# A change to a kernel

A Trainium2 kernel in raw Bass. Each change is traced through the code before it is run; then its result is given, and at the end why.

## The inputs

From the reference program:

~~~python
kernel_name = 'mk_decoder_postln_d2_seqx_r4_0fb831'
~~~

The reference program's inputs, by name, type and shape:

~~~text
x: float32 [8, 256, 256]
ctx_1024: float32 [8, 256, 256]
L0_attn_Wq: float32 [256, 256]
L0_attn_Wk: float32 [256, 256]
L0_attn_Wv: float32 [256, 256]
L0_attn_Wo: float32 [256, 256]
L0_attn_bo: float32 [256]
L0_attn_ln_g: float32 [256]
L0_attn_ln_b: float32 [256]
L0_attn_q_gamma: float32 [64]
L0_attn_k_gamma: float32 [64]
L0_xattn_wq_w: float32 [256, 1024]
L0_xattn_wq_b: float32 [1024]
L0_xattn_wk_w: float32 [256, 1024]
L0_xattn_wk_b: float32 [1024]
L0_xattn_wv_w: float32 [256, 1024]
L0_xattn_wv_b: float32 [1024]
L0_xattn_mk: float32 [1, 128, 1024]
L0_xattn_mv: float32 [1, 128, 1024]
L0_xattn_wo_w: float32 [1024, 256]
L0_xattn_wo_b: float32 [256]
L0_ffn_gamma: float32 [256]
L0_ffn_beta: float32 [256]
L0_ffn_Wr: float32 [256, 8]
L0_ffn_br: float32 [8]
L0_ffn_W1: float32 [8, 256, 1024]
L0_ffn_b1: float32 [8, 1024]
L0_ffn_W2: float32 [8, 1024, 256]
L0_ffn_b2: float32 [8, 256]
L1_attn_A_log: float32 [256, 16]
L1_attn_D: float32 [256]
L1_attn_dt_proj_w: float32 [256, 64]
L1_attn_dt_proj_b: float32 [256]
L1_attn_x_proj_w: float32 [64, 256]
L1_attn_B_proj_w: float32 [16, 256]
L1_attn_C_proj_w: float32 [16, 256]
L1_xattn_Wq: float32 [256, 256]
L1_xattn_bq: float32 [256]
L1_xattn_Wk: float32 [256, 256]
L1_xattn_bk: float32 [256]
L1_xattn_Wv: float32 [256, 256]
L1_xattn_bv: float32 [256]
L1_xattn_Wo: float32 [256, 256]
L1_xattn_bo: float32 [256]
L1_ffn_Wg: float32 [256, 8]
L1_ffn_Wu: float32 [8, 256, 512]
L1_ffn_Wd: float32 [8, 512, 256]
L1_ffn_W1: float32 [256, 512]
L1_ffn_W2: float32 [512, 256]
~~~

## The kernel

This version passes the check below. Parts that the changes do not touch are left out, as marked.

~~~python
import concourse.bass as bass
from concourse import mybir
from contextlib import ExitStack
ALU = mybir.AluOpType
ACT = mybir.ActivationFunctionType
AX = mybir.AxisListType
TOP_K = 2
SLOTS = 256
LN_EPS = 1e-5
RMS_EPS = 1e-8
SCALE = 64 ** -0.5
DT_MIN, DT_MAX = 0.001, 0.1
def attention_layers(nc, sems, x_in, ctx_in, x, empty, w):
    fp32, fp32r = mybir.dt.float32, mybir.dt.float32r
    B, S, D = x_in.shape
    HX, MEM = 16, w["mvx"].shape[0]
    P0, PX = 2, HX // 2
    ND, KD = S // 128, D // 128
# ... lines 19 to 28 left out
    with ctx:
        def sb(n, shape, dt=fp32):
            return ctx.enter_context(nc.sbuf_tensor(f"a_{n}", shape, dt))
# ... lines 32 to 34 left out
        def pair_of(n, shape):
            return [sb(n + part, shape, fp32r) for part in ("_high", "_low")]
# ... lines 37 to 79 left out
        mv = {n: sb(f"mv_{n}", [128, ND, 2]) for n in ("x", "x1", "xo")}
# ... lines 81 to 84 left out
        ps = [ctx.enter_context(nc.psum_tensor(f"a_ps{n}", [128, 512], fp32)) for n in range(8)]
        ps_s, PT_BANK, LAST_PT_BANK = ps[0:3], 3, 4
        rows = lambda b: x[:, ND * b:ND * b + ND, :]
        tok = lambda s: slice(s * 128, s * 128 + 128)
# ... lines 89 to 93 left out
        pt_bank = lambda n: ps[PT_BANK if n < NS // 2 else PT_BANK + n % 2]
# ... lines 95 to 99 left out
            return (v - lag) // 4 if v >= lag and (v - lag) % 4 == 0 and (v - lag) // 4 < UNITS // 4 else None
        JOBS_AT = {}
        def put(v, kind, b, part=0, parts=1):
            if 0 <= b < B:
                JOBS_AT.setdefault(v, []).append((kind, b, part, parts))
        for t in range(-3, B + 3):
# ... lines 106 to 114 stand in the diff
            v = NS + UX * i
            for at, kind, b in ((0, "k6", i), (1, "k7", i), (2, "q3", i), (11, "q4", i), (16, "q5", i), (16, "ctxT", i + 1), (17, "q6", i),
                                (18, "q7", i), (19 if i >= 0 else 17, "x1T", i + 1), (19, "k0", i + 1), (20, "k1", i + 1), (21, "k2", i + 1), (22, "k3", i + 1),
                                (23, "k4", i + 1), (24, "q0", i + 1), (29, "q1", i + 1), (30, "k5", i + 1), (31, "q2", i + 1)):
                put(v + at, kind, b)
            for p in range(PX):
                put(v + 3 + p, "ox", i - 1, p, PX)
            for s in range(ND):
                for part in range(KD):
                    put(v + 12 + 2 * s + part, f"v{s}1", i, part, KD)
# ... lines 125 to 131 stand in the diff
        for v in range(FIRST, END):
            m = pair_at(v, V_LAG)
            for kind, b, part, parts in JOBS_AT.get(v, []) + ([("pv", m, 0, 1)] if m is not None else []):
                if part == 0:
                    if kind in FIXED and v <= SHARED_TO:
                        bank = FIXED[kind]
# ... lines 138 to 146 left out
                if part == parts - 1 and kind != "pv":
# ... lines 148 to 151 left out
        LAST_IN_PT_BANK = max(b for kind, b in BANK if kind == "pv" and BANK[kind, b] == LAST_PT_BANK)
        CHUNKS = [("wo0", 0, 2)] + [("wk", c, 5 + 3 * c) for c in range(4)] + [("mk", c, 16 + 2 * c) for c in range(2)] \
            + [("wv", c, 20 + 3 * c) for c in range(4)] + [("wq", c, 34 + 3 * c) for c in range(4)] + [("wox", c, NS + 18 + 2 * c) for c in range(4)]
        CHUNK_AT = {v: (n, name, c) for n, (name, c, v) in enumerate(CHUNKS)}
        SPLIT_DONE = {name: n + 1 for n, (name, c, v) in enumerate(CHUNKS)}
# ... lines 157 to 183 left out
        def wait_drained(eng, job):
            kind, b = job
            if kind == "pv":
                eng.wait_ge(o_split, b + 1)
            elif kind == "xnT":
                eng.wait_ge(high, HIGH[job] + 1)
            elif kind in ("qk0", "qk1"):
                eng.wait_ge(qk_normed, 2 * b + int(kind[2]) + 1)
            elif kind in ("qkT0", "qkT1"):
                eng.wait_ge(qk_low, 2 * b + int(kind[3]) + 1)
            elif kind == "vs":
                eng.wait_ge(vs_ready, b + 1)
            elif kind == "oself":
# ... lines 197 to 219 left out
        with nc.Block() as block:
# ... lines 221 to 254 left out
            def _(pool):
# ... lines 256 to 265 left out
                def take_root(name, b):
                    pool.wait_ge(ln_var[name], b + 1)
                    nc.gpsimd.tensor_scalar(root[name][:], mv[name][:, :, 1], LN_EPS, None, ALU.add).then_inc(ln_eps[name], 1)
                    pool.wait_ge(ln_eps[name], b + 1)
                    nc.gpsimd.tensor_tensor(root[name][:], root[name][:], minus_half[:], ALU.pow).then_inc(ln_root[name], 1)
                def low_rows(b):
                    pool.wait_ge(high, HIGH["xnT", b] + 1)
                    nc.gpsimd.tensor_tensor(xT[1][:], xnf[:], xT[0][:], ALU.subtract).then_inc(xT_low, 1)
                def add_bias(b, bias, done):
                    nc.gpsimd.tensor_tensor(rows(b), rows(b), bias[:].unsqueeze(1).to_broadcast([128, ND, D]), ALU.add).then_inc(done, 1)
                for v in range(FIRST, END):
# ... lines 277 to 281 left out
                    if r == 4 and 0 <= t + 3 < B:
                        take_root("x", t + 3)
                    if r == 5 and 0 <= t - 2 < B:
                        take_root("x1", t - 2)
# ... lines 286 to 294 left out
                    if r == 13 and 0 <= i - 1 < B:
                        take_root("xo", i - 1)
                    if v - 1 in CHUNK_AT:
                        n, name, c = CHUNK_AT[v - 1]
                        pool.wait_ge(w_high, n + 1)
                        nc.gpsimd.tensor_tensor(chunk_of(name, c, split[name][1]), chunk_of(name, c, staged[name]),
                                                chunk_of(name, c, split[name][0]), ALU.subtract).then_inc(w_low, 1)
            @block.scalar
            def _(act):
                nc.scalar.preload_act_table_set("natural_log_exp_and_others")
                def job(kind, b):
                    act.wait_ge(job_raw, NUMBER[kind, b] + 1)
                    return ps[BANK[kind, b]]
                def drain(kind, b):
                    bank = job(kind, b)
                    if (kind, b) == ("qkT0", 0):
                        act.wait_ge(s_scaled, 1)
                    if kind == "xnT":
# ... lines 313 to 320 left out
                    elif kind in ("qk0", "qk1"):
                        nc.scalar.activation(sq[:, int(kind[2]), :], bank[:], ACT.Square).then_inc(squared, 1)
                    elif kind in ("qkT0", "qkT1"):
                        for n, dst in enumerate((qself, kself)):
# ... lines 325 to 327 left out
                    elif kind == "vs":
# ... lines 329 to 360 left out
                for v in range(FIRST, END):
# ... lines 362 to 368 left out
                    if m is not None:
                        act.wait_ge(o_raw, m + 1)
                        dst = oTs[0][:, m % P0, :] if m < SELF_PAIRS else oT[0][:, m % PX, :]
                        nc.scalar.copy(dst, ps[BANK["pv", m]][:, 0:S]).then_inc(o_high, 1)
# ... lines 373 to 386 left out
            def _(dve):
                def job(kind, b):
                    dve.wait_ge(job_raw, NUMBER[kind, b] + 1)
                    return ps[BANK[kind, b]]
                def first_reader(kind, b):
                    bank = job(kind, b)
                    if kind == "oself":
# ... lines 394 to 398 left out
                    else:
                        s, half = int(kind[1]), int(kind[2])
                        of = slice(half * 512, half * 512 + 512)
                        nc.vector.tensor_tensor(vx[:, s, of], bank[:], bvx[:, of], ALU.add).then_inc(vx_ready, 1)
                def low_part(kind, b):
                    dve.wait_ge(high, HIGH[kind, b] + 1)
                    bank = ps[BANK[kind, b]]
                    if kind in ("qkT0", "qkT1"):
                        of = tok(int(kind[3]))
                        for n, dst in enumerate((qself, kself)):
                            last = nc.vector.scalar_tensor_tensor(dst[1][:, b % 2, :, of], bank[:, 256 * n:256 * n + 256].rearrange("p (m s) -> p m s", m=P0),
                                                                  qkg[:, n:n + 1], dst[0][:, b % 2, :, of], ALU.mult, ALU.subtract)
                        last.then_inc(qk_low, 1)
                    elif kind == "ctxT":
                        nc.vector.tensor_tensor(cT[1][:], by_kd(bank[:]), cT[0][:], ALU.subtract).then_inc(c_low, 1)
                    elif kind == "x1T":
                        nc.vector.tensor_tensor(xT[1][:], by_kd(bank[:]), xT[0][:], ALU.subtract).then_inc(x1_low, 1)
                    elif kind[0] == "k":
                        p = int(kind[1])
                        nc.vector.scalar_tensor_tensor(ks[1][:, p, 0:S], bank[:, 0:S], bkx[:, p:p + 1], ks[0][:, p, 0:S], ALU.add, ALU.subtract).then_inc(k_low, 1)
                    else:
                        p = int(kind[1])
                        nc.vector.scalar_tensor_tensor(qs[1][:, p % Q_RING, :], bank[:, 0:S], bqx[:, p:p + 1], qs[0][:, p % Q_RING, :],
                                                       ALU.add, ALU.subtract).then_inc(q_low, 1)
                def norm_stats(name, b):
                    for s in range(ND):
                        last = nc.vector.bn_stats(st[name][:, s, :], x[:, ND * b + s, :])
                    last.then_inc(ln_stats[name], 1)
                def norm_aggr(name, b):
                    dve.wait_ge(ln_stats[name], b + 1)
                    for s in range(ND):
                        last = nc.vector.bn_aggr(mv[name][:, s, :], st[name][:, s, :])
                    last.then_inc(ln_var[name], 1)
                def normalise(name, b, dst):
                    dve.wait_ge(ln_root[name], b + 1)
                    for s in range(ND):
                        last = nc.vector.tensor_scalar(dst[:, s, :], x[:, ND * b + s, :], mv[name][:, s, 0:1], root[name][:, s:s + 1], ALU.subtract, ALU.mult)
# ... lines 436 to 446 left out
                def norm_qk(b, s):
                    dve.wait_ge(rms_done, b + 1)
                    bank = ps[BANK[f"qk{s}", b]]
                    nc.vector.tensor_tensor(sq[:, s, :].rearrange("p (h d) -> p h d", d=64), bank[:].rearrange("p (h d) -> p h d", d=64),
                                            rms_root[:, s * 8:s * 8 + 8].unsqueeze(2).to_broadcast([128, 8, 64]), ALU.mult).then_inc(qk_normed, 1)
                for v in range(FIRST, END):
# ... lines 453 to 462 left out
                    if m is not None:
                        dve.wait_ge(o_high, m + 1)
                        parts = [t_[:, m % P0, :] for t_ in oTs] if m < SELF_PAIRS else [t_[:, m % PX, :] for t_ in oT]
                        nc.vector.tensor_tensor(parts[1], ps[BANK["pv", m]][:, 0:S], parts[0], ALU.subtract).then_inc(o_split, 1)
# ... lines 467 to 475 left out
                    for kind, b in DONE_AT.get(v, []):
                        if kind[0] == "o" or kind[0:2] in ("v0", "v1"):
                            first_reader(kind, b)
                        elif kind in WITH_HIGH and kind != "xnT":
# ... lines 480 to 483 left out
                    if 0 <= t + 3 < B:
                        b = t + 3
                        if r == 2:
                            dve.wait_ge(x_loaded[b], 16)
                            norm_stats("x", b)
                        if r == 3:
                            norm_aggr("x", b)
                        if r == 6:
                            if b >= 1:
                                dve.wait_ge(job_raw, NUMBER["xnT", b - 1] + 1)
                            normalise("x", b, xn)
                    if 0 <= t - 2 < B:
                        b = t - 2
                        if r == 4:
                            dve.wait_ge(x1_sum, b + 1)
                            norm_stats("x1", b)
# ... lines 500 to 504 left out
                    if 0 <= i < B:
                        if r == 12:
                            dve.wait_ge(xo_sum, i + 1)
                            norm_stats("xo", i)
# ... lines 509 to 518 left out
                    if v == FIRST + 7:
                        dve.wait_ge(qkv_high, 1)
                        nc.vector.tensor_tensor(wqkv[1], staged["wqkv"], wqkv[0], ALU.subtract).then_inc(qkv_low, 1)
                dve.wait_ge(ln_done["xo"], B)
            @block.tensor
            def _(pe):
# ... lines 525 to 537 left out
                def scores(u):
# ... lines 539 to 549 left out
                    for a, b in ((0, 0), (1, 0), (0, 1)):
                        for h in range(2):
                            of = slice(64 * h, 64 * h + 64)
# ... lines 553 to 569 left out
                def weighted_values(m):
# ... lines 571 to 573 left out
                    if BEFORE["pv", m] is not None:
                        wait_drained(pe, BEFORE["pv", m])
# ... lines 576 to 582 left out
                    for k in range(kx):
                        for h in range(2):
                            last = nc.tensor.matmul(ps[BANK["pv", m]][64 * h:64 * h + 64, 0:S], vals[:, k, p * 128 + 64 * h:p * 128 + 64 * h + 64],
                                                    pT[:, m % 2, h, k, :], start=(k == 0), stop=(k == kx - 1))
                    last.then_inc(o_raw, 1)
                def run_job(kind, b, part, parts):
                    bank = ps[BANK[kind, b]]
                    if part == 0 and BEFORE[kind, b] is not None:
                        wait_drained(pe, BEFORE[kind, b])
                    if kind == "xnT":
                        pe.wait_ge(ln_done["x"], b + 1)
                        last = transposed(bank, xn)
                    elif kind == "vs":
# ... lines 596 to 599 left out
                    elif kind in ("qk0", "qk1"):
                        s = int(kind[2])
                        last = product(bank[:], [(both(xT, lambda t: t[:, k, tok(s)]), both(wqkv, lambda t: t[:, k, 0:2 * D])) for k in range(KD)])
                    elif kind in ("qkT0", "qkT1"):
# ... lines 604 to 607 left out
                    elif kind == "oself":
# ... lines 609 to 618 left out
                    elif kind == "ox":
                        pe.wait_ge(o_split, SELF_PAIRS + PX * b + part + 1)
                        pe.wait_ge(w_low, SPLIT_DONE["wox"])
                        for s in range(ND):
                            last = product(bank[:, s * D:s * D + D], [(both(oT, lambda t: t[:, part, tok(s)]), both(wox, lambda t: t[:, part, :]))],
                                           start=(part == 0 and s == 0), stop=(part == PX - 1 and s == ND - 1))
# ... lines 625 to 633 left out
                    else:
                        s, half, k = int(kind[1]), int(kind[2]), part
# ... lines 636 to 638 left out
                    if part == parts - 1:
# ... lines 640 to 654 left out
def moe_layer(nc, block, sems, name, x, x_out, ready, arrivals, carried, early_loads, w_router, b_router, ln_rows, w_up, b_up, w_down, b_down, table, results, act, shared, renorm):
    fp32, fp32r, i32, u32 = mybir.dt.float32, mybir.dt.float32r, mybir.dt.int32, mybir.dt.uint32
    D = x.shape[2]
# ... lines 658 to 671 left out
    AHEAD = 3 if FT > 4 else 2
    X_STEP = FT - 2
    assert X_STEP > FT - 1 - AHEAD and (shared or 3 < FT - AHEAD)
    GROUP = 4
    GROUPS = TT // GROUP
# ... lines 677 to 684 stand in the diff
    columns = lambda j: 128 * parts_of(j)
    half_at = lambda j: 2 * ORDER[j - TILES_SHARED] if parts_of(j) == 2 else DOUBLES + ORDER[j - TILES_SHARED]
    transfers = lambda j, bufs: 16 * sum(parts_of(i) for i in range(TILES_SHARED, j + 1) if i % bufs == j % bufs)
    single = lambda n: n >= shared and parts_of(n - shared + TILES_SHARED) == 1
    split_weights = lambda n: not single(n)
# ... lines 690 to 714 left out
    with ctx:
        def sb(n, shape, dt=fp32):
            return ctx.enter_context(nc.sbuf_tensor(f"{name}_{n}", shape, dt))
# ... lines 718 to 733 left out
        ones = sb("ones", [128, 128])
# ... lines 735 to 738 left out
        stats = sb("stats", [128, TT, 6])
        mv = sb("mv", [128, TT, 2])
        rstd = sb("rstd", [128, TT])
        xT_r = sb("xT_r", [128, 2, KD, 256 if shared else 128])
        prob = carried["logits"] if shared else sb("prob", [128, TT, E])
        red = sb("red", [128, TT])
# ... lines 745 to 815 left out
        ps = [ctx.enter_context(nc.psum_tensor(f"{name}_ps{n}", [128, 512], fp32)) for n in range(8)]
        ps_h, ps_t, ps_r = ps[0:4], ps[6], ps[7] if shared else ps[3]
        ps_ct = ps[7][:, D:2 * D]
        ps_lg, ps_rank, ps_tot, ps_id = ps_r[:, 0:TT * E], ps_r[:, TT * E:2 * TT * E], ps_r[:, 2 * TT * E:3 * TT * E], ps_r[:, 3 * TT * E:3 * TT * E + COLS]
        ps_wt = ps[7][:, 0:2 * COLS].rearrange("p (v n) -> p v n", v=2)
        ps_hid = [ps[r][:, 0:SLOTS] for r in range(RING)]
        ps_y = [ps[4 + b][:].rearrange("p (s d) -> p s d", s=2) for b in range(2)]
# ... lines 823 to 841 left out
        def make_low(op, n, c, done):
            wb = n % W_SETS
            op(chunk(c, (w1s[wb][1], w2s[wb][1])), chunk(c, arrived(n)),
               chunk(c, (w1s[wb][0], w2s[wb][0])), ALU.subtract).then_inc(done, 1)
# ... lines 846 to 854 left out
        s_var = sem("s_var"); s_rstd = sem("s_rstd"); s_double = sem("s_double")
# ... lines 856 to 858 left out
        w_high = sem("w_high"); w_low_pool = sem("w_low_pool"); w_low_dve = sem("w_low_dve"); bias_ready = sem("bias_ready"); min_ready = sem("min_ready")
        h_raw = sem("h_raw"); h_act = sem("h_act"); h_high = sem("h_high"); h_high_act = sem("h_high_act"); h_split = sem("h_split"); h_whole = sem("h_whole"); h_used = sem("h_used")
        y_copied = sem("y_copied")
        s_wt = sem("s_wt"); s_by_number = sem("s_by_number"); s_low_hot = sem("s_low_hot"); s_numbers = sem("s_numbers"); s_from = sem("s_from"); s_by_weight = sem("s_by_weight"); s_weights = sem("s_weights"); s_pool = sem("s_pool"); weighted = sem("weighted"); landed = [sem(f"landed{b}") for b in range(Y_BUFS)]; b1_loaded = [sem(f"b1_loaded{b}") for b in range(B_BUFS)]
        s_sum = sem("s_sum")
        if arrivals is None:
# ... lines 865 to 874 stand in the diff
        def _(sp):
            rows_ready(sp)
            if ln_rows is not None:
                for n in range(2):
                    sp.dma_start(bcast[:, n, :], ln_rows[n].partition_broadcast(128)).then_inc(s_rows[n], 16)
            if not shared:
# ... lines 881 to 910 left out
            for g in range(GROUPS):
                t = slice(g * GROUP, (g + 1) * GROUP)
# ... lines 913 to 933 left out
            if arrivals is not None:
                for part, done in zip(arrived_parts, arrived_sems):
                    sp.dma_start(arrived_rows[:, part], result_rows[:, part]).then_inc(done, 16)
            else:
                for n, part in enumerate(PARTS):
                    sp.dma_start(fin[:, part], result_rows[:, part]).then_inc(s_fin[n], 16)
                for n, part in enumerate(PARTS):
                    if n < LAST:
                        sp.wait_ge(s_norm, n + 1)
                    else:
                        sp.wait_ge(s_ended, 1)
                    sp.dma_start(by_tile(x_out)[:, part, :], x[:, part, :]).then_inc(s_out, 16)
                sp.wait_ge(s_out, 16 * len(PARTS))
        @block.gpsimd
        def _(pool):
# ... lines 949 to 956 left out
            nc.gpsimd.memset(ones[:], 1.0).then_inc(s_gconst, 1)
# ... lines 958 to 971 left out
            nc.gpsimd.affine_select(out=tri[:], in_=ones[:], compare_op=ALU.is_gt, fill=0.0, base=0,
# ... lines 973 to 980 left out
            def link(ins):
                chain[0] += 1
                ins.then_inc(s_pool, 1)
                pool.wait_ge(s_pool, chain[0])
            def slot_weights():
# ... lines 986 to 988 left out
                link(nc.gpsimd.tensor_tensor(wt_low[:], by_choice, wt_high[:], ALU.subtract))
                pool.wait_ge(s_numbers, 1)
                for part, values in enumerate((wt_high, wt_low)):
                    value = values[:].rearrange("p k t -> p (k t)").unsqueeze(2).to_broadcast([128, PAIRS, COLS])
                    link(nc.gpsimd.tensor_tensor(digits[:, :, part, :], high_hot, value, ALU.mult))
# ... lines 994 to 1000 left out
            def destinations():
# ... lines 1002 to 1004 left out
                link(nc.gpsimd.tensor_tensor(pad[:], dump[:], pad[:], ALU.subtract))
                link(nc.gpsimd.tensor_tensor(pad[:], pad[:], row_f[:], ALU.subtract))
# ... lines 1007 to 1044 left out
            if arrivals is None:
                link(nc.gpsimd.memset(minus_half[:], -0.5))
                for n, part in enumerate(PARTS[:LAST]):
                    pool.wait_ge(s_mv, n + 1)
                    link(nc.gpsimd.tensor_scalar(rstd[:, part], mv[:, part, 1], LN_EPS, None, ALU.add))
                    link(nc.gpsimd.tensor_tensor(rstd[:, part], rstd[:, part], minus_half[:, 0:part.stop - part.start], ALU.pow))
                    link(nc.gpsimd.tensor_scalar(shift[:, part], mv[:, part, 0], -1.0, None, ALU.mult))
                    nc.gpsimd.tensor_tensor(shift[:, part], shift[:, part], rstd[:, part], ALU.mult).then_inc(s_shift, 1)
        @block.scalar
        def _(act_e):
            rows_ready(act_e)
            def take_root(cols, count):
                act_e.wait_ge(s_var, count)
                nc.scalar.activation(rstd[:, cols], rstd[:, cols], ACT.Sqrt).then_inc(s_rstd, 1)
# ... lines 1059 to 1069 left out
            def scale_row(t):
# ... lines 1071 to 1073 left out
                nc.scalar.activation(xn_of(t), xn_of(t), ACT.Copy, scale=rstd[:, t:t + 1]).then_inc(s_scaled, 1)
            for g in range(GROUPS if not shared else 0):
                if ln_rows is not None and g == 0:
                    take_root(slice(0, GROUP), 1)
                    for t in range(GROUP):
                        scale_row(t)
                for t in range(g * GROUP, (g + 1) * GROUP):
# ... lines 1081 to 1084 left out
                    if ln_rows is not None and t + GROUP < TT:
                        if t % GROUP == 0:
                            take_root(slice((g + 1) * GROUP, (g + 2) * GROUP), g + 2)
# ... lines 1088 to 1153 left out
            for j in range(TILES):
# ... lines 1155 to 1157 left out
                    elif j + 1 < TILES:
                        hidden(j + 1, ft + AHEAD - FT)
                    if new_weights(j + LOOK):
                        high_part(weights_of(j + LOOK), j + LOOK, ft)
                    if rows_at(j, ft) is not None:
                        split_x_high(rows_at(j, ft))
# ... lines 1164 to 1173 stand in the diff
                    last.then_inc(s_norm, 1)
                act_e.wait_ge(s_norm, LAST)
        @block.vector
        def _(dve):
            rows_ready(dve)
            chain, norms = [0], [0]
            def link(ins):
                chain[0] += 1
                ins.then_inc(s_dve, 1)
                dve.wait_ge(s_dve, chain[0])
            def norm_stats(cols):
                group = range(cols.start, cols.stop)
                for t in group:
                    last = nc.vector.bn_stats(stats[:, t, :], x[:, t, :])
                link(last)
                for t in group:
                    last = nc.vector.bn_aggr(mv[:, t, :], stats[:, t, :])
                link(last)
                nc.vector.tensor_scalar(rstd[:, cols], mv[:, cols, 1], LN_EPS, None, ALU.add).then_inc(s_var, 1)
            def inverse_root(cols, done=None):
                norms[0] += 1
                dve.wait_ge(s_rstd, norms[0])
                taken = nc.vector.reciprocal(rstd[:, cols], rstd[:, cols])
# ... lines 1197 to 1200 left out
            for g in range(GROUPS):
# ... lines 1202 to 1204 left out
                if ln_rows is not None:
                    norm_stats(slice(g * GROUP, (g + 1) * GROUP))
                    if g == 0:
                        dve.wait_ge(s_rows[0], 16)
                    for t in range(g * GROUP, (g + 1) * GROUP):
                        nc.vector.scalar_tensor_tensor(xn_of(t), x[:, t, :], mv[:, t, 0:1], bcast[:, 0, :], ALU.subtract, ALU.mult).then_inc(s_centred, 1)
                    inverse_root(slice(g * GROUP, (g + 1) * GROUP), s_inverse)
            def softmax_scores():
# ... lines 1213 to 1222 left out
                link(nc.vector.tensor_reduce(red[:], prob[:], AX.X, ALU.max))
                nc.vector.tensor_tensor(prob[:], prob[:], red[:].unsqueeze(2).to_broadcast([128, TT, E]), ALU.subtract).then_inc(s_soft, 1)
            def probabilities():
# ... lines 1226 to 1228 left out
                link(nc.vector.tensor_reduce(red[:], prob[:], AX.X, ALU.add))
                link(nc.vector.reciprocal(red[:], red[:]))
                link(nc.vector.tensor_tensor(prob[:], prob[:], red[:].unsqueeze(2).to_broadcast([128, TT, E]), ALU.mult))
# ... lines 1232 to 1239 left out
            def choices():
                nc.vector.tensor_copy(topf[:], topi[:, :, 0:2])
                link(nc.vector.tensor_tensor(wsum[:], top[:, :, 0], top[:, :, 1], ALU.add))
                if renorm:
                    link(nc.vector.reciprocal(red[:], wsum[:]))
                    nc.vector.tensor_tensor(wt[:], top[:, :, 0:2], red[:].unsqueeze(2).to_broadcast([128, TT, 2]), ALU.mult).then_inc(s_wt, 1)
# ... lines 1246 to 1253 left out
            def counts():
# ... lines 1255 to 1258 left out
                link(nc.vector.tensor_tensor(tot[:], incl[:], tot[:], ALU.subtract))
            pairs_end, singles_end, paired, to_pair, to_single = [cnt[:, 2 + n, :] for n in range(5)]
            def tile_bounds():
# ... lines 1262 to 1265 left out
                nc.vector.tensor_tensor_scan(pairs_end, ones[:, 0:E], cnt[:, 0, :], 0.0, ALU.mult, ALU.add)
                nc.vector.tensor_tensor_scan(singles_end, ones[:, 0:E], cnt[:, 1, :], 0.0, ALU.mult, ALU.add)
                link(nc.vector.tensor_scalar(paired, cnt[:, 0, :], 256.0, None, ALU.mult))
                nc.vector.tensor_scalar(to_single, singles_end, -128.0, 128.0 * HALVES, ALU.mult, ALU.add)
                link(nc.vector.scalar_tensor_tensor(to_pair, pairs_end, 256.0, paired, ALU.mult, ALU.subtract))
                link(nc.vector.scalar_tensor_tensor(to_single, pairs_end, -256.0, to_single, ALU.mult, ALU.add))
            def tile_experts():
                for n, (end, place) in enumerate(((pairs_end, pairs_to), (singles_end, singles_to))):
# ... lines 1274 to 1310 left out
            def low_digits(c):
                n = slice(c * PAIRS // 4, (c + 1) * PAIRS // 4)
# ... lines 1313 to 1368 left out
            def split_x(j):
# ... lines 1370 to 1372 left out
                nc.vector.tensor_tensor(xT[:, b, 1], view, xT[:, b, 0], ALU.subtract).then_inc(xT_split, 1)
# ... lines 1374 to 1379 left out
            def split_hidden(j, ft):
                number, half, wb = weights_of(j)
                n, r, of = j * FT + ft, ft % RING, slice(0, columns(j))
# ... lines 1383 to 1410 left out
                if b_up is not None:
                    nc.vector.scalar_tensor_tensor(hs[1][:, r, of], hid, nb1[:, wb, ft:ft + 1], hs[0][:, r, of], ALU.add, ALU.subtract).then_inc(h_split, 1)
                else:
                    nc.vector.tensor_tensor(hs[1][:, r, of], hid, hs[0][:, r, of], ALU.subtract).then_inc(h_split, 1)
# ... lines 1415 to 1473 left out
                        split_x(rows_at(j, ft))
                if not routed(j):
                    add_shared(j)
            if b_down is not None:
                dve.wait_ge(s_sum, TT)
# ... lines 1479 to 1501 stand in the diff
        def _(pe):
            rows_ready(pe)
            pe.sem_inc(xT_raw, 2)
            pe.sem_inc(h_used, FT + 1)
            if shared:
# ... lines 1507 to 1509 left out
            def constant(e):
                pe.wait_ge(s_ctp, 1)
                pe.wait_ge(s_ctw[e % CT_RING], (e // CT_RING + 1) * 16)
                for ft in range(FT):
                    c = slice(ft % 4 * 32, ft % 4 * 32 + 32)
# ... lines 1515 to 1525 left out
            def occupy(count):
                for n in range(count):
                    nc.tensor.matmul(ps[5][:, 0:D], ident[:], bcast[:, 1, :], start=True, stop=True)
# ... lines 1529 to 1556 left out
            def count_slots():
# ... lines 1558 to 1561 left out
                nc.tensor.matmul(ps_tot, ones[:], hot_cols, start=True, stop=True).then_inc(s_cnt, 1)
# ... lines 1563 to 1569 left out
            def constant_rows():
                pe.wait_ge(s_parts, 1)
                nc.tensor.matmul(ps_ct, share[:], ct_parts[:], start=True, stop=False)
                nc.tensor.matmul(ps_ct, ones[0:E, :], b2s[:], start=False, stop=True).then_inc(s_ctr, 1)
# ... lines 1574 to 1602 left out
            def up(j, ft):
                number, half, wb = weights_of(j)
                n = j * FT + ft
                of = slice(ft * 128, (ft + 1) * 128)
# ... lines 1607 to 1656 left out
            for j in range(TILES):
                for ft in range(FT):
# ... lines 1659 to 1665 left out
                        weights_by_slot()
                    if rows_at(j, ft) is not None:
                        transposes(rows_at(j, ft))
                    if ft + AHEAD < FT:
                        up(j, ft + AHEAD)
                    elif j + 1 < TILES:
# ... lines 1672 to 1683 stand in the diff
                    last.then_inc(s_summed, 1)
    return last_landed
def state_space_and_linear_layers(nc, block, sems, used_sems, x, arrivals, carried, early, S, w, ctx_in, lw):
    fp32 = mybir.dt.float32
    TT, D = x.shape[1:]
# ... lines 1689 to 1692 left out
    CH, NB, TC = T // W, W // S, W // 128
# ... lines 1694 to 1697 left out
    assert arrived_parts == [slice(0, 2), slice(2, 4)] + [slice(c * TC, c * TC + TC) for c in range(1, CH)]
    LAST = CH - 1
# ... lines 1700 to 1705 left out
    with ctx:
        def sb(n, shape, dt=fp32):
            return ctx.enter_context(nc.sbuf_tensor(f"s_{n}", shape, dt))
# ... lines 1709 to 1722 left out
        stats = {z: sb(f"stats_{z}", [128, TC, 6]) for z in "yz"}
        mv = {z: sb(f"mv_{z}", [128, TC, 2]) for z in "yz"}
        rstd = {z: sb(f"rstd_{z}", [128, TC]) for z in "yz"}
# ... lines 1726 to 1737 left out
        xnT = sb("xnT", [128, 2, KD, S])
# ... lines 1739 to 1754 left out
        cols = lambda c: slice(c % 2 * W, (c % 2 + 1) * W)
# ... lines 1756 to 1765 left out
        def router_jobs_at(u):
            return [(job, u // N - behind) for job, behind in [ROUTER_JOBS[u % N]] if 0 <= u // N - behind < LAST - 1] if u % N in ROUTER_JOBS else []
# ... lines 1768 to 1771 left out
        SEQS, ND = T // S, S // 128
# ... lines 1773 to 1781 left out
        JOBS += [f"{j}.{LAST}" for j in BEHIND_JOBS.values()] + [f"{j}.{LAST - 1}" for j in ("G0", "G1", "H")]
        NUMBER = {j: i for i, j in enumerate(JOBS)}
        on_dve = lambda j: j[0] in "DZ"
        COUNT = {j: sum(on_dve(m) == on_dve(j) for m in JOBS[:i + 1]) for j, i in NUMBER.items()}
# ... lines 1786 to 1798 left out
        s_stats, s_var, s_eps, s_rstd, s_mean, s_shift, s_norm = [{z: sem(f"{n}_{z}") for z in "yz"} for n in ("stats", "var", "eps", "rstd", "mean", "shift", "norm")]
# ... lines 1800 to 1830 left out
        def _(pool):
# ... lines 1832 to 1840 left out
            def arrived_root(n):
                cols = arrived_parts[n]
                pool.wait_ge(m_var, n + 1)
                nc.gpsimd.tensor_scalar(rstd_m[:, cols], mv_m[:, cols, 1], LN_EPS, None, ALU.add).then_inc(m_eps, 1)
# ... lines 1845 to 1852 left out
            def add_arrived(n, choice, half):
                cols = slice(arrived_parts[n].start + 2 * half, arrived_parts[n].start + 2 * half + 2)
# ... lines 1855 to 1860 left out
            def last_root(i):
                z, cols = "yz"[i // 2], slice(i % 2 * 2, i % 2 * 2 + 2)
                pool.wait_ge(f_var, i + 1)
                nc.gpsimd.tensor_scalar(rstd[z][:, cols], mv[z][:, cols, 1], LN_EPS, None, ALU.add).then_inc(f_eps, 1)
                pool.wait_ge(f_eps, i + 1)
                nc.gpsimd.tensor_tensor(rstd[z][:, cols], rstd[z][:, cols], minus_half[:, 0:2], ALU.pow).then_inc(f_root, 1)
# ... lines 1867 to 1873 left out
            def inverse_root(c, z):
                pool.wait_ge(s_var[z], c + 1)
                if c >= 1:
                    pool.wait_ge(s_norm[z], c)
                nc.gpsimd.tensor_scalar(rstd[z][:], mv[z][:, :, 1], LN_EPS, None, ALU.add).then_inc(s_eps[z], 1)
                nc.gpsimd.tensor_scalar(shift[z][:], mv[z][:, :, 0], -1.0, None, ALU.mult).then_inc(s_mean[z], 1)
                pool.wait_ge(s_eps[z], c + 1)
                nc.gpsimd.tensor_tensor(rstd[z][:], rstd[z][:], minus_half[:], ALU.pow).then_inc(s_rstd[z], 1)
                pool.wait_ge(s_rstd[z], c + 1)
                pool.wait_ge(s_mean[z], c + 1)
                nc.gpsimd.tensor_tensor(shift[z][:], shift[z][:], rstd[z][:], ALU.mult).then_inc(s_shift[z], 1)
# ... lines 1885 to 1893 left out
            def low_part(n):
                pool.wait_ge(carried["high"], n + 1)
                of = lambda up, down: chunk_of(n, up, down)
                nc.gpsimd.tensor_tensor(of(carried["up_parts"][1], carried["down_parts"][1]), of(carried["up"], carried["down"]),
                                        of(carried["up_parts"][0], carried["down_parts"][0]), ALU.subtract).then_inc(carried["low"], 1)
# ... lines 1899 to 1940 left out
            add_bias(LAST, 0)
            add_bias(LAST, 1)
# ... lines 1943 to 1945 left out
        def _(act):
# ... lines 1947 to 1985 left out
            def normalise(c, z):
                act.wait_ge(s_shift[z], c + 1)
                for t in range(TC):
                    last = nc.scalar.activation(x[:, c * TC + t, :], x[:, c * TC + t, :], ACT.Identity, bias=shift[z][:, t:t + 1], scale=rstd[z][:, t:t + 1])
                last.then_inc(s_norm[z], 1)
# ... lines 1991 to 1995 left out
            def columns_again(c, half):
                b = taken(f"X{half}.{c}")
                nc.scalar.copy(xnT[:, half], b.rearrange("p (k s) -> p k s", k=KD)).then_inc(j_act, 1)
# ... lines 1999 to 2033 left out
            def router_columns(c, half):
                b = taken(f"G{half}.{c}")
                nc.scalar.copy(xnT[:, half], b.rearrange("p (k s) -> p k s", k=KD)).then_inc(j_act, 1)
# ... lines 2037 to 2108 left out
            for half in range(2):
                of = slice(half * S, half * S + S)
                nc.scalar.copy(halves(ysum[:, LAST % 2, :])[:, :, of], halves(y_ps[:])[:, :, of]).then_inc(y_copied, 1)
            for job in BEHIND_JOBS.values():
                behind(LAST, job)
            for job in ("G0", "G1", "H"):
                router(job, LAST - 1)
        @block.vector
        def _(dve):
# ... lines 2118 to 2137 left out
            def row_statistics(c, z):
# ... lines 2139 to 2141 left out
                for t in range(TC):
                    last = nc.vector.bn_stats(stats[z][:, t, :], x[:, c * TC + t, :])
                last.then_inc(s_stats[z], 1)
                dve.wait_ge(s_stats[z], c + 1)
                for t in range(TC):
                    last = nc.vector.bn_aggr(mv[z][:, t, :], stats[z][:, t, :])
                last.then_inc(s_var[z], 1)
# ... lines 2149 to 2160 left out
            def arrived_statistics(n):
# ... lines 2162 to 2166 left out
                for t in group:
                    last = nc.vector.bn_stats(stats_m[:, t, :], x[:, t, :])
# ... lines 2169 to 2173 left out
            def normalise_arrived(n):
                dve.wait_ge(m_root, n + 1)
                for t in range(arrived_parts[n].start, arrived_parts[n].stop):
                    last = nc.vector.tensor_scalar(x[:, t, :], x[:, t, :], mv_m[:, t, 0:1], rstd_m[:, t:t + 1], ALU.subtract, ALU.mult)
                last.then_inc(m_norm, 1)
            def last_statistics(i):
                z, half = "yz"[i // 2], i % 2
                if z == "y":
                    dve.wait_ge(j_act, COUNT[f"Y{half}.{LAST}"])
                    dve.wait_ge(s_shift["y"], LAST)
                else:
                    dve.wait_ge(j_dve, COUNT[f"Z{half}.{LAST}"])
                    dve.wait_ge(s_shift["z"], LAST)
                for t in (2 * half, 2 * half + 1):
                    last = nc.vector.bn_stats(stats[z][:, t, :], x[:, LAST * TC + t, :])
                last.then_inc(f_stats, 1)
                dve.wait_ge(f_stats, i + 1)
                for t in (2 * half, 2 * half + 1):
                    last = nc.vector.bn_aggr(mv[z][:, t, :], stats[z][:, t, :])
                last.then_inc(f_var, 1)
            def last_normalise(i):
                z, half = "yz"[i // 2], i % 2
                dve.wait_ge(f_root, i + 1)
                for t in (2 * half, 2 * half + 1):
                    last = nc.vector.tensor_scalar(x[:, LAST * TC + t, :], x[:, LAST * TC + t, :], mv[z][:, t, 0:1], rstd[z][:, t:t + 1], ALU.subtract, ALU.mult)
# ... lines 2199 to 2267 left out
        def _(pe):
# ... lines 2269 to 2306 left out
            def rows_back(c, half):
                bank = start(f"Y{half}.{c}")
                pe.wait_ge(y_copied, c + 1 + half * (c == LAST))
# ... lines 2310 to 2315 left out
            def columns_again(c, half):
                bank, b = start(f"X{half}.{c}"), 2 * c + half
                if c < LAST:
                    pe.wait_ge(s_norm["y"], c + 1)
# ... lines 2320 to 2333 left out
            def router_columns(c, half):
                bank, b = start(f"G{half}.{c}"), 2 * c + half
                pe.wait_ge(s_norm["z"], c + 1)
# ... lines 2337 to 2458 left out
    FT, D = w_down.shape[2], w_down.shape[3]
# ... lines 2460 to 2467 left out
def decoder(nc, a, out):
    fp32 = mybir.dt.float32
    B, S, D = a["x"].shape
# ... lines 2471 to 2483 left out
    with nc.sbuf_tensor("tokens", [128, T // 128, D], fp32) as tokens:
        attention_layers(nc, sems, a["x"], a["ctx"], tokens, tables, a)
        layer_ends()
        with nc.Block() as block:
            with ExitStack() as ctx:
# ... lines 2489 to 2492 left out
                ctx.enter_context(nc.sbuf_tensor("rest", [128, T // 128 * TOP_K * D - carried["floats"]], fp32))
# ... lines 2494 to 2498 left out
                arrivals = (arrived, [slice(0, 2), slice(2, 4), slice(4, 8), slice(8, 12), slice(12, 16)], [nc.alloc_semaphore(f"arrived{n}") for n in range(5)])
# ... lines 2500 to 2502 left out
                rows_done = state_space_and_linear_layers(nc, block, sems, expert_sems, tokens, arrivals, carried, (early, last_landed), S, a, a["ctx"], {n[2:]: t for n, t in a.items() if n.startswith("l_")})
                moe_layer(nc, block, sems, "m1", tokens, flat(out), rows_done, None, carried, None, a["wr1"], None, None, a["up1"], None, a["down1"], None,
                          tables[1], results[1], ACT.Gelu, True, True)
def kernel(**inputs):
# ... lines 2507 to 2510 left out
    def tiles(a):
# ... lines 2512 to 2543 left out
~~~

## The check

Each version is built for the chip and then run in the instruction-level simulator with its race detector on. The run must end, and the outputs must be finite and agree with the reference within bounds. A version can fail by a data race, a semaphore race, a deadlock, NaN or inf, wrong values, a read of memory that it has not written, or a refusal by the build. The simulator fills memory that was never written with NaN and refuses most reads of bytes that still belong to an earlier tile.

## Change 1, to the kernel above

~~~diff
--- before.py
+++ after.py
@@ -106,9 +106,9 @@
             v = U0 * t
             put(v, "xnT", t + 2)
             put(v + 2, "oself", t - 2)
+            put(v + 4, "vs", t + 2)
             put(v + 4, "qkT0", t + 1)
             put(v + 5, "qkT1", t + 1)
-            put(v + 5, "vs", t + 2)
             put(v + 6, "qk0", t + 2)
             put(v + 7, "qk1", t + 2)
         for i in range(-1, B + 1):
@@ -125,7 +125,7 @@
                     put(v + 25 + 2 * s + part, f"v{s}0", i + 1, part, KD)
         FIRST, END = -24, UNITS + 18
         NUMBER, BANK, BEFORE, HIGH, DONE_AT = {}, {}, {}, {}, {}
-        FIXED = {"qk0": 6, "qkT0": 6, "qk1": 7, "qkT1": 7, "xnT": 5, "vs": 5, "oself": 5, "pv": LAST_PT_BANK}
+        FIXED = {"qk0": 6, "qkT0": 6, "qk1": 7, "qkT1": 7, "xnT": 5, "vs": 5, "oself": LAST_PT_BANK, "pv": LAST_PT_BANK}
         WITH_HIGH = ("xnT", "qkT0", "qkT1", "ctxT", "x1T") + tuple(f"k{p}" for p in range(PX)) + tuple(f"q{p}" for p in range(PX))
         last_in, order, busy_to = {}, {5: -3, 6: -2, 7: -1}, {}
         HELD_TO, SHARED_TO = NS - 10, NS - 8
@@ -677,8 +677,8 @@
     ENDS = (0, 2, 5, TT // 2, TT // 2 + 3, TT - 2, TT)
     PARTS = [slice(a, b) for a, b in zip(ENDS, ENDS[1:])]
     LAST = len(PARTS) - 1
-    SUMMED_ON_PE = [(n, PARTS[n].start) for n in range(1, LAST)]
-    bank_summed = {t + i: (k, i) for k, (n, t) in enumerate(SUMMED_ON_PE) for i in range(2)}
+    SUMMED_ON_PE = {n: range(part.start, part.stop - 1) for n, part in enumerate(PARTS)}
+    BANK_OF_PART = {0: (7, 0), LAST: (7, 1), **{n: (n - 1, 0) for n in range(1, LAST)}}
     PAIRS = 2 * TT
     routed = lambda j: j >= TILES_SHARED
     parts_of = lambda j: 2 if not routed(j) or ORDER[j - TILES_SHARED] < DOUBLES else 1
@@ -865,10 +865,12 @@
             s_fin = [sem(f"s_fin{n}") for n in range(len(PARTS))]; s_ended = sem("s_ended"); s_shift = sem("s_shift"); s_norm = sem("s_norm"); s_mv = sem("s_mv"); s_summed = sem("s_summed")
             s_out = sem("s_out")
         def summed(t):
-            if t not in bank_summed:
-                return x[:, t, :]
-            bank, half = bank_summed[t]
-            return ps[bank][:, half * D:half * D + D]
+            for n, tiles in SUMMED_ON_PE.items():
+                if t in tiles:
+                    bank, half = BANK_OF_PART[n]
+                    half += t - tiles.start
+                    return ps[bank][:, half * D:half * D + D]
+            return x[:, t, :]
         last_landed = [(landed[j % Y_BUFS], transfers(j, Y_BUFS)) for j in range(TILES - Y_BUFS, TILES)]
         by_tile = lambda a: a.rearrange("(t p) d -> p t d", p=128)
         @block.sync
@@ -1164,10 +1166,10 @@
                 if routed(j):
                     result(j)
             if arrivals is None:
-                for n, part in enumerate(PARTS):
-                    if n == LAST:
-                        take_root(part, 1)
-                        break
+                nc.scalar.activation(red[:, 0:1], ones[:, 0:1], ACT.Sqrt)
+                for n, part in enumerate(PARTS[:LAST]):
+                    if n == LAST - 1:
+                        take_root(PARTS[LAST], 1)
                     act_e.wait_ge(s_shift, n + 1)
                     for t in range(part.start, part.stop):
                         last = nc.scalar.activation(x[:, t, :], summed(t), ACT.Identity, bias=shift[:, t:t + 1], scale=rstd[:, t:t + 1])
@@ -1479,23 +1481,24 @@
             if arrivals is None:
                 for n, part in enumerate(PARTS):
                     dve.wait_ge(s_fin[n], 16)
-                    own = slice(part.start + 2 if part.start in bank_summed else part.start, part.stop)
+                    own = part.stop - 1
                     for choice in range(2):
                         link(nc.vector.tensor_tensor(x[:, own, :], x[:, own, :], fin[:, own, choice, :], ALU.add))
-                    if n == LAST:
-                        norm_stats(part)
-                        break
-                    if part.start in bank_summed:
-                        dve.wait_ge(s_summed, bank_summed[part.start][0] + 1)
-                    for t in range(part.start, part.stop):
+                    nc.vector.bn_stats(stats[:, own, :], x[:, own, :])
+                    dve.wait_ge(s_summed, n + 1)
+                    for t in SUMMED_ON_PE[n]:
                         last = nc.vector.bn_stats(stats[:, t, :], summed(t))
                     link(last)
                     for t in range(part.start, part.stop):
                         last = nc.vector.bn_aggr(mv[:, t, :], stats[:, t, :])
-                    last.then_inc(s_mv, 1)
+                    if n < LAST:
+                        last.then_inc(s_mv, 1)
+                    else:
+                        link(last)
+                        nc.vector.tensor_scalar(rstd[:, part], mv[:, part, 1], LN_EPS, None, ALU.add).then_inc(s_var, 1)
                 inverse_root(PARTS[LAST])
                 for t in range(PARTS[LAST].start, TT):
-                    last = nc.vector.tensor_scalar(x[:, t, :], x[:, t, :], mv[:, t, 0:1], rstd[:, t:t + 1], ALU.subtract, ALU.mult)
+                    last = nc.vector.tensor_scalar(x[:, t, :], summed(t), mv[:, t, 0:1], rstd[:, t:t + 1], ALU.subtract, ALU.mult)
                 last.then_inc(s_ended, 1)
                 dve.wait_ge(s_ended, 1)
         @block.tensor
@@ -1672,12 +1675,14 @@
                         up(j + 1, ft + AHEAD - FT)
                     down(j, ft)
             if arrivals is None:
-                for n in range(34):
+                for n in range(30):
                     nc.tensor.matmul(ps[6][:, 0:128], ident[:], ident[:], start=True, stop=True)
                 pe.wait_ge(y_shared, TILES_SHARED)
-                for n, first in SUMMED_ON_PE:
+                for n, tiles in SUMMED_ON_PE.items():
                     pe.wait_ge(s_fin[n], 16)
-                    for t in (first, first + 1):
+                    if n == LAST:
+                        pe.wait_ge(s_norm, 1)
+                    for t in tiles:
                         addends = (x[:, t, :], fin[:, t, 0, :], fin[:, t, 1, :])
                         for i, rows_of in enumerate(addends):
                             last = nc.tensor.matmul(summed(t), ident[:], rows_of, start=(i == 0), stop=(i == len(addends) - 1))
~~~

### Trace

1. Hunks in order.
 - Jobs: `vs` of sequence t+2 moves from v+5 to v+4, listed before `qkT0`.
 - `FIXED`: `oself` moves from PSUM bank 5 to bank 4 (`LAST_PT_BANK`), the bank of `pv`.
 - `SUMMED_ON_PE` becomes a dict over all parts, and `BANK_OF_PART` adds bank 7.
 - `summed(t)` searches that dict.
 - ACT: a Sqrt of `ones[:, 0:1]` into `red[:, 0:1]` is added, the loop covers `PARTS[:LAST]`, and the root of the last part is taken before part 4.
 - DVE: only the last tile of each part is added on DVE. It waits on `s_summed` n+1, and the last part writes `rstd` and increments `s_var` inline. The closing `tensor_scalar` reads `summed(t)`.
 - PE: 30 filler matmuls instead of 34, all six parts are summed, and a wait `s_norm` >= 1 precedes the last.

2. Bank 5 after the move. For a step t with v = 8t (B = 8, two self pairs of four units each, so 8 units per sequence), bank 5 takes `xnT` at v and `vs` at v+4. `vs` waits through `BEFORE` for `high` of `xnT`, and the next `xnT` waits for `vs_ready`. Does `vs` now run too early for its operands? It needs the xT halves of `xnT`. `low_rows` on Pool waits only for `high` of that `xnT`, which the ACT drain of the earlier job gives. The unit of `low_rows` is left out, but its printed wait names nothing later than v. For sequence 0, t = -2 and `vs` stands at -12. The weight split on DVE is at FIRST+7 = -17, before it. `NUMBER`, `HIGH` and `DONE_AT` are rebuilt from the same list, so PE and the drains keep one order. No cycle appears in the printed lines.

3. Ring of the self values: does an earlier `vs` overwrite values still being read? `V_LAG` is left out, but can be bounded. `oself(b)` is at 8b+18 and must follow pv of pair 2b+1 at 8b+4+V_LAG. The copy of pair 2b+2 into `oTs[...][:, m % P0]` with P0 = 2 should follow `oself(b)`, so 8b+8+V_LAG is 8b+18 or more. That puts V_LAG at 10 to 13. The last reader of values b is then at 8b+14 to 8b+17. A ring of four is refilled at 8b+20, which is later. The ring depth and its wait are left out, so this closes only as far as the printed schedule goes.

4. Bank 4 in the attention part. The sequence there is pv(2b+1), oself(b), pv(2b+2). `oself` waits `o_split` 2b+2, given by the DVE subtraction, which itself follows `o_high`, so both readers of the bank are done. pv(2b+2) waits for the drain of `oself` through `wait_drained`. Can that wait form a cycle? In DVE's loop the `m is not None` block precedes `DONE_AT`. If the pv and `oself` shared a unit on both engines (V_LAG of 10 and no offset), DVE would wait for `o_high` of a pv that waits for the `oself` drain. For 11 to 13 the pv is a later unit and nothing closes a loop. The deciding lag is in the left-out lines, so this remains a residual risk, not a finding.

5. Bank 4 when the transposes of P take it over (`pt_bank`, n >= NS//2). `LAST_IN_PT_BANK` counts only `pv`. Is an `oself` left after the last such pv? With NS = 64, `SHARED_TO` = 56. `oself` falls at 8t+2, so the last fixed one is at 50, and 58 goes to the allocator. `pv` recurs every 4 units, so the last one with v <= 56 is at 53 to 56. That pv is behind the drain of the `oself` at 50 by its `BEFORE` chain. The same marker therefore covers it.

6. Final part of the last layer, by numbers. TT = 16, ENDS = 0, 2, 5, 8, 11, 14, 16 and LAST = 5. PE tiles are {0}, {2,3}, {5,6}, {8,9}, {11,12}, {14}. Banks: tile 0 in 7 columns 0:256; parts 1 to 4 in banks 0 to 3; tile 14 in bank 7 columns 256:512. Each range is one tile short of its part, so `own = part.stop - 1` (1, 4, 7, 10, 13, 15) is exactly the remainder. Every tile is summed once. The integer index gives `x[:, own, :]` and `fin[:, own, choice, :]` both as [128, 256].

7. Bank 7 twice. Tile 0's group ends with `s_summed` = 1. DVE runs `bn_stats` on it, `link(last)`, then `s_mv` = 1. Pool gives `s_shift` = 1, and ACT reads `summed(0)` and raises `s_norm` to 1 after tile 1. PE waits `s_norm` >= 1 before tile 14. Both engines' reads of bank 7 are then complete. The Trainium skill's PSUM page says `start` clears the whole bank's written bits per quadrant but not the data, and tile 0 is no longer accumulating, so nothing is lost. The group for tile 14 uses three matmuls, start on the first.

8. Earlier use of bank 7: `ps_r` and `ps_wt` for the router and the slot weights. PE's first new write waits `s_fin[0]`, a DMA of gathered results. The weights read from bank 7 fed those results, so these readers precede it through the landing semaphores. The bulk readers of banks 0 to 3 precede in the same way, as PE now waits `s_fin[0]` before `s_fin[1]`.

9. Counts and cycles. `s_summed` rises 1 to 6, and DVE waits n+1 for n = 0 to 5. PE at n = 5 needs `s_norm` 1, which needs only part 0. ACT at n = 4 runs `take_root(PARTS[LAST], 1)`, waiting `s_var` 1. DVE gives that after part 5, which needs `s_summed` 6, which needs `s_norm` 1, already given at n = 0. There is no cycle. ACT then does part 4, so `s_norm` reaches 5 = LAST, which SP and ACT both expect. `ln_rows` is None here, so `s_var` has no other increment and `norms[0]` is 1 with `s_rstd` 1.

10. Data on DVE. The own-tile adds are linked before its `bn_stats`. That instruction is followed by those of the PE tiles and `link(last)` on the same strict-FIFO queue. For part 5, `link(last)` covers `bn_aggr` before `tensor_scalar` reads `mv`. Closing reads: tile 14 from PSUM bank 7, tile 15 from x. ACT may at that time read bank 3 (part 4), a different bank, so no collision. The write of `x[:, 14, :]` follows PE's read through `s_summed` 6. A single tensor input from PSUM into VectorE is legal.

11. New ACT instruction: does `red[:, 0:1]` race with DVE? DVE's printed last use of `red` is the reciprocal and `wt` product, ended by `s_wt`. The weights and results ACT handled descend from it. `ones` is a memset on Pool under `s_gconst`, used long before on PE for the counts. The output is not read again, and input 1.0 gives a finite root.

12. PE operands: `x` for tiles 0 and 14 is complete by `y_shared` = TILES_SHARED, the same wait that covers all tiles. Removing four filler matmuls changes no semaphore.

13. Forecast. No certain fault is found. The riskiest new access is the second use of bank 7 by tile 14, closed by `pe.wait_ge(s_norm, 1)`. The remaining doubt is the unseen lag between `oself` and the next `pv` in bank 4, which could only appear as a deadlock. A pass is expected.

Verdict before the run: it passes the check (chance of passing: 83 in 100).

### Result

The version passed the check. It also gave the right result on a Trainium2 chip.

## Why change 1 passed

A near version failed with a data race:

~~~text
PsumBankConflict: PSUM bank conflict (core 0): PE WRITE(m1_ps7) and the earlier Activation READ(m1_ps7) both use PSUM bank 7, partitions 0-31, and nothing orders them: the earlier instruction is Activation instruction #1942 and engine PE is only synchronized with Activation instructions through #1940.
Prior Instruction I-22066 : ACT Activation wait:S[m1_s_shift]>=1 out=[dt.float32@tokens_set:[[4096, 128], [1, 256]]] in=[dt.float32@m1_ps7_set:[[512, 128], [1, 256]], dt.float32@m1_shift_set:[[16, 128], [1, 1]], dt.float32@m1_rstd_set:[[16, 128], [1, 1]], 0] func=ActivationFunctionType.Identity 
[cut]
~~~

From that version to this one:

~~~diff
--- before.py
+++ after.py
@@ -1681,4 +1681,6 @@
                 for n, tiles in SUMMED_ON_PE.items():
                     pe.wait_ge(s_fin[n], 16)
+                    if n == LAST:
+                        pe.wait_ge(s_norm, 1)
                     for t in tiles:
                         addends = (x[:, t, :], fin[:, t, 0, :], fin[:, t, 1, :])
~~~

The easiest place to break is PSUM bank 7 in the last layer. `BANK_OF_PART` gives it to part 0 and to part `LAST`: tile 0 in columns 0:256, tile 14 in 256:512. ACT reads tile 0's sum in `nc.scalar.activation(x[:, t, :], summed(t), ...)`, and PE later writes tile 14's sum to the same bank.

Without the two added lines, PE has only `pe.wait_ge(s_fin[n], 16)` before tile 14. That is a DMA arrival and says nothing about ACT's read. The near version's message shows this: the earlier instruction I-22066 waits `m1_s_shift` >= 1, reads 256 columns of `m1_ps7` and writes `tokens`, so it is ACT's read for tile 0. PE was synchronized with ACT only through #1940, and the read is #1942. The PE instruction is cut off; likely it is tile 14's first matmul.

`pe.wait_ge(s_norm, 1)` closes it. `s_norm` rises after tile 1 of part 0, behind that read, and `s_shift` follows DVE's `bn_stats` on tile 0. The wait cannot cycle, because part 0 needs only `s_summed` 1.

The deciding rule is per bank, not per column. The message applies it, and the Trainium skill's PSUM page states it: different engines on one bank and quadrant collide even at disjoint columns.

The trace in hindsight. The forecast was right. Step 7 decided it: it followed tile 0 from `s_summed` through `s_mv` and `s_shift` to `s_norm` and closed bank 7 with the line the near version lacks. Step 9 rightly found no cycle.

Steps 2, 3, 4, 5, 8, 11 and 12 rested partly on left-out lines: the unit of `low_rows`, the ring depth, `V_LAG`, the allocator, the readers of banks 0 to 3 and 7, ACT's link to `s_wt`, and the increments of `y_shared`. The ring of four in step 3 was a guess. The passing run settles the deadlock doubt of step 4 for this build, without showing the lag's value.

To carry over. When two accumulation results are placed in different columns of one PSUM bank and quadrant, and another engine reads the first without waiting for the second, check that the PE's second write waits for that read; a wait on the DMA arrival of the new operands does not by itself give that order.
